# A change to a kernel

A Trainium2 kernel in Tile. Each change is traced through the code before it is run; then its result is given, and at the end why.

## The inputs

From the reference program:

~~~python
kernel_name = 'mk_adj_preln_d4_adj_512_44c83b'
~~~

The reference program's inputs, by name, type and shape:

~~~text
x: float32 [3327, 512]
adj: int32 [3327, 3327]
L0_gnn_W: float32 [512, 512]
L0_gnn_a_src: float32 [8, 64]
L0_gnn_a_dst: float32 [8, 64]
L1_gnn_W: float32 [512, 512]
L1_gnn_a_l: float32 [4, 128]
L1_gnn_a_r: float32 [4, 128]
L2_gnn_W: float32 [512, 512]
L2_gnn_attn: float32 [1024, 1]
L3_gnn_W: float32 [8, 512, 64]
L3_gnn_a: float32 [8, 128]
~~~

## The kernel

This version passes the check below. Parts that the changes do not touch are left out, as marked.

~~~python
import itertools
from contextlib import ExitStack
import concourse.bass as bass
import concourse.tile as tile
from concourse import mybir
from concourse.ap import dram_disjoint_views
from concourse.masks import make_identity
from concourse._compat import with_exitstack
F32 = mybir.dt.float32
U8 = mybir.dt.uint8
BF16 = mybir.dt.bfloat16
I32 = mybir.dt.int32
# ... lines 13 to 15 left out
P = 128
# ... lines 17 to 19 left out
HEADS = [8, 4, 1, 8]
SELF = [True, True, False, False]
ELU = [False, True, True, False]
BANK = 512
# ... lines 24 to 28 left out
ROW = 528
GROUP = 4
# ... lines 31 to 34 left out
def tile_gat_dense(ctx: ExitStack, tc: tile.TileContext, x, adjT, ws, avs, out):
# ... lines 36 to 38 left out
    KC = F // P
    NL = len(HEADS)
    HF = F // 2
    def rows(t):
# ... lines 43 to 45 left out
    def split(n):
        cuts = [(NT * i + n - 1) // n for i in range(n + 1)]
        return [list(range(a, b)) for a, b in zip(cuts, cuts[1:])]
# ... lines 49 to 52 left out
    wpool = ctx.enter_context(tc.tile_pool(name="wpool", bufs=1))
# ... lines 54 to 57 left out
    mpool = ctx.enter_context(tc.tile_pool(name="mpool", bufs=4))
    epool = ctx.enter_context(tc.tile_pool(name="epool", bufs=3))
    work = ctx.enter_context(tc.tile_pool(name="work", bufs=2))
    small = ctx.enter_context(tc.tile_pool(name="small", bufs=4))
    dram = ctx.enter_context(tc.tile_pool(name="dram", bufs=1, space=bass.MemoryType.DRAM))
    ps_o = ctx.enter_context(tc.tile_pool(name="ps_o", bufs=5, space=bass.MemoryType.PSUM))
    ps_t = ctx.enter_context(tc.tile_pool(name="ps_t", bufs=1, space=bass.MemoryType.PSUM))
# ... lines 65 to 71 left out
    loops_d = [dram.tile([rows(t), NT * P], U8, name=f"loops_{t}") for t in range(NT)]
    plain_d = [dram.tile([rows(t), NT * P], U8, name=f"plain_{t}") for t in range(NT)]
    x_d = [[x[t * P:t * P + rows(t), :] for t in range(NT)]]
    for l in range(1, NL):
        x_d.append([dram.tile([rows(t), F], F32, name=f"x_{l}_{t}") for t in range(NT)])
    x_d.append([out[t * P:t * P + rows(t), :] for t in range(NT)])
    def first_mask(t, blks):
        p, c0, wd = rows(t), blks[0] * P, width(blks)
# ... lines 80 to 82 left out
        m = mpool.tile([P, WMAX], U8, name="m")
# ... lines 84 to 102 left out
    def load_mask(l, t, blks):
        p, c0, wd = rows(t), blks[0] * P, width(blks)
        m = mpool.tile([P, WMAX], U8, name="m")
        nc.sync.dma_start(m[:p, :wd], (loops_d if SELF[l] else plain_d)[t][:, c0:c0 + wd])
        return m
    class Layer:
        def __init__(self, l):
            self.l, self.H, self.D = l, HEADS[l], F // HEADS[l]
# ... lines 111 to 133 left out
        def project(self, t, xt):
            l, H, D, p = self.l, self.H, self.D, rows(t)
# ... lines 136 to 141 left out
            rstd = small.tile([P, 1], F32, name="rstd")
            nc.gpsimd.tensor_tensor(rstd[:p], ve[:p], minus_half[:p], OP.pow)
            xn = work.tile([P, F], F32, name="xn")
            nc.vector.tensor_scalar(xn[:p], xt[:p], mv[:p, 0:1], rstd[:p], OP.subtract, OP.mult)
            pt = ps_t.tile([P, KC, P], F32, name="pt")
            for k in range(KC):
                nc.tensor.transpose(pt[:, k, :p], xn[:p, k * P:(k + 1) * P], ident[:p, :p])
            hT = work.tile([P, KC, P], F32, name="hT")
            nc.scalar.activation(hT[:, :, :p], pt[:, :, :p], AF.Relu)
# ... lines 151 to 174 left out
        def targets(self, tiles):
            H = self.H
            n = len(tiles) * H
            flat = work.tile([P, P], F32, name="flat")
            nc.gpsimd.tensor_copy(flat[:, :n].rearrange("p (t h) -> p t h", h=H),
                                  self.ab[:, tiles[0]:tiles[-1] + 1, 0, :H])
            pt = ps_t.tile([P, KC, P], F32, name="pt")
            nc.tensor.transpose(pt[:n, 0, :], flat[:, :n], ident)
            aTs = work.tile([P, P], F32, name="aTs")
            nc.vector.tensor_copy(aTs[:n], pt[:n, 0, :])
            nc.sync.dma_start(self.aT[tiles[0] * H:tiles[0] * H + n, :], aTs[:n])
# ... lines 186 to 211 left out
    def attend(L, blks, heads, per_bank, xs, us, mean, first):
# ... lines 213 to 216 left out
        slots = [every[i:i + per_bank] for i in range(0, len(every), per_bank)]
        po = [ps_o.tile([P, BANK], F32, name="po") for _ in slots]
        where = {hb: (o, i * DV) for o, s in zip(po, slots) for i, hb in enumerate(s)}
# ... lines 220 to 223 left out
        for t in range(NT):
            p = rows(t)
            m = first_mask(t, blks) if first else load_mask(l, t, blks)
            for h, arow in zip(heads, arows):
# ... lines 228 to 231 left out
                if acc is not None:
# ... lines 233 to 245 left out
        if acc is not None:
# ... lines 247 to 250 left out
        for o, slot in zip(po, slots):
            n = len(slot)
            if den1 is not None:
# ... lines 254 to 260 left out
            else:
                for i, (h, b) in enumerate(slot):
                    if h == 0:
                        nc.vector.tensor_scalar(us[b][:rows(b)], den[:rows(b), i:i + 1], 0.0, None, OP.is_equal)
                nc.vector.tensor_scalar_max(rden[:, :n], den, TINY)
                nc.vector.reciprocal(rden[:, :n], rden[:, :n])
            for i, (h, b) in enumerate(slot):
                r = rows(b)
                xc = xs[b][:r, h * D:(h + 1) * D]
                num = o[:r, i * DV:i * DV + D]
                if ELU[l]:
# ... lines 272 to 280 left out
    def load_x(l, t):
        xt = xpool.tile([P, F], F32, name="xt")
        nc.sync.dma_start(xt[:rows(t)], x_d[l][t])
        return xt
    L = Layer(0)
    for tiles in CHUNKS[0]:
        for t in tiles:
            L.project(t, load_x(0, t))
        L.targets(tiles)
    for l in range(NL):
# ... lines 291 to 296 left out
        for ci, blks in enumerate(CHUNKS[l]):
# ... lines 298 to 300 left out
                attend(L, blks, range(h0, h0 + group), per_bank, xs, us, mean, l == 0 and h0 == 0)
            for b in blks:
                r = rows(b)
                if not SELF[l] and not ELU[l]:
                    nc.vector.scalar_tensor_tensor(xs[b][:r], mean[:r], us[b][:r], xs[b][:r], OP.mult, OP.add)
                nc.scalar.dma_start(x_d[l + 1][b], xs[b][:r])
                if nxt is not None and (b < EARLY or b in CHUNKS[l][-1]):
                    nxt.project(b, xs[b])
            if nxt is not None and (blks[-1] < EARLY or blks is CHUNKS[l][-1]):
                nxt.targets(blks)
            elif nxt is not None:
                late.append(blks)
        for blks in late:
            for b in blks:
                if b >= EARLY:
                    nxt.project(b, load_x(l + 1, b))
            nxt.targets(blks)
        L = nxt
def twice(ap, gap):
    return bass.AP(tensor=ap.tensor, offset=ap.offset,
                   ap=[list(ap.ap[0]), [gap, 2], list(ap.ap[-1])])
class Weights:
    def __init__(self, nc, pool, work, l, ws, avs):
        F = ws[l].shape[0]
        HF, KC = F // 2, F // P
        self.l, self.H, self.D = l, HEADS[l], F // HEADS[l]
        self.nc, self.work, self.HF = nc, work, HF
        self.w = pool.tile([P, KC, 2, HF + 8], F32, name="w")
        self.av = pool.tile([P, 2, F], F32, name="av", bufs=1)
        for s in range(2):
            nc.sync.dma_start(self.w[:, :, s, :HF],
                              ws[l][:, s * HF:(s + 1) * HF].rearrange("(k p) n -> p k n", p=P))
            nc.sync.dma_start(self.av[:, s, :], bass.AP(tensor=avs[l].tensor, offset=avs[l].offset + s * F,
                                                        ap=[[0, P], [1, F]]))
        if self.H < 8:
            nc.vector.memset(self.w[:, :, :, HF + self.H:], 0.0)
        self.left = [(s, k) for s in range(2) for k in range(KC)]
    def fold(self):
        if not self.left:
            return
        nc, HF = self.nc, self.HF
        s, k = self.left.pop(0)
        prod = self.work.tile([P, 2 * HF], F32, name="prod", bufs=1)
        nc.vector.tensor_mul(prod.rearrange("p (s n) -> p s n", s=2), self.w[:, k, :, :HF],
                             self.av[:, s, :].rearrange("p (s n) -> p s n", s=2))
        nc.vector.tensor_reduce(self.w[:, k, s, HF:HF + self.H],
                                prod.rearrange("p (h d) -> p h d", d=self.D), AX.X, OP.add)
def centred(nc, xt, small, work):
    st = small.tile([P, nc.vector.BN_STATS_DIM], F32, name="st")
    nc.vector.bn_stats(st, xt)
    mv = small.tile([P, nc.vector.BN_AGGR_DIM], F32, name="mv")
    nc.vector.bn_aggr(mv, st)
    xn = work.tile([P, xt.shape[1]], F32, name="xn")
    nc.vector.tensor_scalar(xn, xt, mv[:, 0:1], None, OP.subtract)
    ve = small.tile([P, 1], F32, name="ve")
# ... lines 356 to 372 stand in the diff
def turned(nc, xn, ident, ps_t):
    KC = xn.shape[1] // P
    pt = ps_t.tile([P, KC, P], F32, name="pt")
    for k in range(KC):
        nc.tensor.transpose(pt[:, k, :], xn[:, k * P:(k + 1) * P], ident)
    return pt
def cut(nc, pt, work):
    hT = work.tile(list(pt.shape), F32, name="hT")
    nc.scalar.activation(hT, pt, AF.Relu)
    return hT
def projected(nc, W, hT, ps_v):
    KC = hT.shape[1]
    HF = KC * P // 2
    pv = ps_v.tile([P, 2, BANK], F32, name="pv")
    for s in range(2):
        for k in range(KC):
            nc.tensor.matmul(pv[:, s, :HF + 8], hT[:, k, :], W.w[:, k, s, :],
                             start=(k == 0), stop=(k == KC - 1))
    return pv
def scaled(nc, pv, rstd, work):
    v = work.tile([P, ROW], F32, name="v", bufs=3)
    nc.scalar.activation(v.rearrange("p (s n) -> p s n", s=2), pv[:, :, :ROW // 2], AF.Copy, scale=rstd)
    return v
def centred_by_scalar(nc, xt, small, work):
    F = xt.shape[1]
    waste = work.tile([P, F], F32, name="waste", bufs=1)
    nm = small.tile([P, 1], F32, name="nm")
    nc.scalar.activation(waste, xt, AF.Copy, scale=-1.0 / F, accum_out=nm)
    xn = work.tile([P, F], F32, name="xn")
    nc.scalar.activation(xn, xt, AF.Identity, bias=nm)
    squares = small.tile([P, 1], F32, name="squares")
    waste = work.tile([P, F], F32, name="waste", bufs=1)
    nc.scalar.activation(waste, xn, AF.Square, accum_out=squares)
    ve = small.tile([P, 1], F32, name="ve")
    nc.scalar.activation(ve, squares, AF.Copy, scale=1.0 / F, bias=EPS)
    return xn, ve
class Slots:
    class Part:
        def __init__(self, pool, name, blocks):
            self.blocks, c = [], 0
            for t0, t1 in blocks:
                k = CAPS[t0] if t0 >= min(DENSE) else 1
                self.blocks.append((t0, t1, k, c))
                c += (t1 - t0) * k
            self.columns = c
            self.idx = pool.tile([P, c], I32, name="idx" + name)
            self.twice = pool.tile([P, c], I32, name="twice" + name)
    def __init__(self, pool, NT):
        self.parts = [self.Part(pool, "a", [(18, NT)]), self.Part(pool, "b", [(1, 18), (0, 1)])]
    def __call__(self, t, k, twice=False, count=1):
        for p in self.parts:
            for t0, t1, n, c in p.blocks:
                if t0 <= t < t1:
                    at = c + (t - t0) * n + k
                    return (p.twice if twice else p.idx)[:, at:at + count]
@with_exitstack
def tile_gat_stack(ctx: ExitStack, tc: tile.TileContext, x, adj, adjT, ws, avs, out):
# ... lines 430 to 436 left out
    dram = ctx.enter_context(tc.tile_pool(name="dram", bufs=1, space=bass.MemoryType.DRAM))
# ... lines 438 to 443 left out
    slots = Slots(const, NT)
# ... lines 445 to 449 left out
    with ExitStack() as c1:
        once = c1.enter_context(tc.tile_pool(name="once", bufs=1))
        wpool = c1.enter_context(tc.tile_pool(name="w0", bufs=1))
        apool = c1.enter_context(tc.tile_pool(name="adj", bufs=3))
        kpool = c1.enter_context(tc.tile_pool(name="key", bufs=3))
        work = c1.enter_context(tc.tile_pool(name="work0", bufs=2))
        small = c1.enter_context(tc.tile_pool(name="small0", bufs=4))
        ps_t = c1.enter_context(tc.tile_pool(name="ps_t0", bufs=1, space=bass.MemoryType.PSUM))
# ... lines 458 to 470 left out
        held = once.tile([P, NT], F32, name="held")
# ... lines 472 to 526 left out
        def rest(t, cand):
            top = small.tile([P, KMAX], F32, name="top")
            pieces, made = [], []
            for r in range(0, KMAX, 8):
                pieces.append(lambda r=r: nc.vector.max(top[:, r:r + 8], cand))
                if r + 8 < KMAX:
                    pieces.append(lambda r=r: nc.vector.match_replace(cand, top[:, r:r + 8], cand, -1.0))
            pieces.append(lambda: counted(t, top))
            pieces.append(lambda: made.append(sorted_in(t)))
# ... lines 536 to 545 left out
        def features(t, vx, xn, ve):
            pv = projected(nc, W, cut(nc, turned(nc, xn, ident, ps_t), work), ps_v)
            rstd = rooted(nc, ve, small, half)
            nc.scalar.activation(vx[:, :ROW].rearrange("p (s n) -> p s n", s=2), pv[:, :, :ROW // 2], AF.Copy,
                                 scale=rstd)
            nc.scalar.activation(vx[:, ROW + F:].rearrange("p (s n) -> p s n", s=2), pv[:, :, ROW // 2 - 8:ROW // 2],
                                 AF.Copy, scale=rstd)
            nc.sync.dma_start(tabx[t * P:(t + 1) * P, :], vx)
        rows = [once.tile([P, 2 * ROW], F32, name=f"vx{i}") for i in range(5)]
        count, pieces, last, normed = None, [], None, None
        with tc.manual_schedule(engines={mybir.EngineType.Pool, mybir.EngineType.DVE}):
            for t in range(NT):
# ... lines 558 to 563 left out
                if t == 1:
                    W = Weights(nc, wpool, work, 0, ws, avs)
# ... lines 566 to 570 left out
                for g in range(SEGS):
                    nc.vector.max(cand[:, g * 8:(g + 1) * 8], key[:, g * SEG:(g + 1) * SEG])
                    if g == SEGS // 2 and last is not None:
                        last()
                        last = None
# ... lines 576 to 579 left out
                if t == 1:
                    while W.left:
                        W.fold()
                if t == 2:
                    own = late_constants()
                if t > 0:
                    last = then
                pieces, then = rest(t, cand)
                vx = rows[t % 5]
                xt = vx[:, ROW:ROW + F]
                nc.scalar.dma_start(xt, x[t * P:(t + 1) * P, :])
                if normed is not None:
# ... lines 592 to 594 left out
            pieces[4:4] = [last]
            for piece in [*pieces, check, then]:
                piece()
        with tc.manual_schedule(engines={mybir.EngineType.Pool, mybir.EngineType.PE,
                                         mybir.EngineType.DVE, mybir.EngineType.Activation}):
            nc.vector.tensor_tensor_scan(base[:, 1:], ones[:, :BINS], count, 0.0, OP.mult, OP.add)
            nc.vector.tensor_mul(o, o, base[:, :BINS].unsqueeze(1).to_broadcast([P, NT, BINS]))
            rank = small.tile([P, NT], F32, name="rank", bufs=1)
            nc.vector.tensor_reduce(rank, o, AX.X, OP.add)
            nc.vector.tensor_add(rank, rank, part)
            nc.sync.dma_start(tabx[:NP, :].rearrange("(t p) c -> p t c", p=P)[:, :, F // 2:F // 2 + 1],
                              rank.unsqueeze(2))
            hi = small.tile([P, NT], F32, name="hi", bufs=1)
            nc.vector.tensor_scalar(hi, rank, 1.0 / P, -(P - 1) / 2.0 / P, OP.mult, OP.add)
            nc.vector.tensor_scalar(hi, hi, ROUND, -ROUND, OP.add, OP.add)
            lo = small.tile([P, NT], F32, name="lo", bufs=1)
            nc.vector.scalar_tensor_tensor(lo, hi, -float(P), rank, OP.mult, OP.add)
            junk = small.tile([P, BINS], F32, name="junk")
            nc.vector.tensor_tensor(junk, base[:, :BINS], limit, OP.is_gt)
            nc.vector.tensor_reduce(wrong[:, 2:3], junk, AX.X, OP.add)
            pn = ps_n.tile([P, BANK], F32, name="pn", bufs=1)
            nc.tensor.matmul(pn[0:1, :3], ones[:, 0:1], wrong, start=True, stop=True)
            worst = small.tile([1, 1], F32, name="worst", bufs=1)
            nc.vector.tensor_reduce(worst, pn[0:1, :3], AX.X, OP.max)
            nc.vector.tensor_copy(bad, worst)
            for i, part_ in enumerate(slots.parts):
                t0, t1 = min(b[0] for b in part_.blocks), max(b[1] for b in part_.blocks)
                high = fixed[:, 304:512] if i == 0 else ps_k.tile([P, BANK], F32, name="high")
                high = high[:, :NT * (t1 - t0)].rearrange("p (t h) -> p t h", h=t1 - t0)
                nc.vector.tensor_tensor(high, ahead[:, t0:t1].unsqueeze(1).to_broadcast([P, NT, t1 - t0]),
                                        hi.unsqueeze(2).to_broadcast([P, NT, t1 - t0]), OP.is_equal)
                n = part_.columns
                if i == 0:
                    (_, _, k, _), = part_.blocks
                    every = once.tile([P, NT, n], F32, name="every")
                    nc.vector.tensor_tensor(every.rearrange("p t (h k) -> p t h k", k=k),
                                            L[:, :, :k].unsqueeze(2).to_broadcast([P, NT, t1 - t0, k]),
                                            high.unsqueeze(3).to_broadcast([P, NT, t1 - t0, k]), OP.mult)
                pi = ps_i.tile([P, BANK], F32, name="pi")
                for t in range(NT):
                    if i == 0:
                        rhs = every[:, t, :]
                        nc.vector.tensor_scalar(low[:, t, :], ahead, lo[:, t:t + 1], None, OP.is_equal)
                    else:
                        rhs = spare[:, t % 2, :]
                        for b0, b1, k, c in part_.blocks:
                            nc.vector.tensor_tensor(
                                rhs[:, c:c + (b1 - b0) * k].rearrange("p (t k) -> p t k", k=k),
                                L[:, t, :k].unsqueeze(1).to_broadcast([P, b1 - b0, k]),
                                high[:, t, b0 - t0:b1 - t0].unsqueeze(2).to_broadcast([P, b1 - b0, k]), OP.mult)
                    nc.tensor.matmul(pi[:, :n], low[:, t, :], rhs, start=(t == 0), stop=(t == NT - 1))
                nc.scalar.activation(part_.idx, pi[:, :n], AF.Copy)
                nc.scalar.activation(part_.twice, pi[:, :n], AF.Copy, scale=2.0)
    with tc.If(nc.values_load(bad[0:1, 0:1]) > 0) as cond:
        tile_gat_dense(tc, x[:N, :], adjT, ws, avs, out)
    with cond.Else():
        tile_gat_lists(tc, x, adj, ws, avs, out, ident, half, slots, L, low, spare, tabx, tabs)
@with_exitstack
def tile_gat_lists(ctx: ExitStack, tc: tile.TileContext, x, adj, ws, avs, out, ident, half, slots, L, low, spare, tabx, tabs):
    nc = tc.nc
# ... lines 655 to 661 stand in the diff
    small = ctx.enter_context(tc.tile_pool(name="small", bufs=4))
    dram = ctx.enter_context(tc.tile_pool(name="dram", bufs=1, space=bass.MemoryType.DRAM))
    before = ctx.enter_context(ExitStack())
    wpool = before.enter_context(tc.tile_pool(name="wpool", bufs=2))
    work = before.enter_context(tc.tile_pool(name="work", bufs=2))
    ps_v = before.enter_context(tc.tile_pool(name="ps_v", bufs=1, space=bass.MemoryType.PSUM))
    xs = [xpool.tile([P, F], F32, name=f"x{t}") for t in range(NT)]
    wide = 3 * P
    found = dram.tile([NP, ND * P // 4], I32, name="found")
    masks = dram.tile([ND // 3, NT, P, wide // 4], I32, name="masks")
    ident_b = spool.tile([P, P], BF16, name="ident_b", bufs=1)
    nc.scalar.activation(ident_b, ident, AF.Copy)
    one, zero = [spool.tile([P, 1], F32, name=n, bufs=1) for n in ("one", "zero")]
    nc.vector.memset(one, 1.0)
    nc.vector.memset(zero, 0.0)
    L, low, spare = [t.rearrange("p a b -> p (a b)") for t in (L, low, spare)]
    def gather(out_, table, which):
        nc.gpsimd.indirect_dma_start(out=out_, out_offset=None, in_=table,
                                     in_offset=bass.IndirectOffsetOnAxis(ap=which, axis=0))
    waiting = []
    def scatter():
        while waiting:
            dst, t, rows = waiting.pop(0)
            nc.gpsimd.indirect_dma_start(out=dst, out_offset=bass.IndirectOffsetOnAxis(ap=slots(t, 0), axis=0),
                                         in_=rows, in_offset=None)
    class Tile:
        def __init__(self, l, t, W):
            self.l, self.t, self.W = l, t, W
            first = GROUP - 1 if l == 0 else GROUP
            self.k0 = [0] + list(range(first, CAPS[t], GROUP))
            self.own = first - 1 if l == 0 else 0
            self.groups = []
        def fetch(self):
            l, t = self.l, self.t
            i = len(self.groups)
            k0 = self.k0[i]
            n = (self.k0 + [CAPS[t]])[i + 1] - k0
            g = gpool.tile([P, GROUP, ROW], F32, name="g")
            for q in range(n):
                if l > 0 and k0 + q == 0:
                    nc.sync.dma_start(g[:, 0, :], tabs[l % 2][t * P:(t + 1) * P, :])
                elif l > 0:
                    gather(g[:, q, :], tabs[l % 2], slots(t, k0 + q))
                elif k0 + q == self.own:
                    gather(g[:, q:q + 2, :].rearrange("p q n -> p (q n)"), tabx, slots(t, 0))
                else:
                    gather(g[:, q, :], tabx.rearrange("r (s n) -> (r s) n", s=2),
                           slots(t, k0 + q + (k0 == 0), twice=True))
            self.groups.append((k0, n, g))
        def scored(self, i):
            H = HEADS[self.l]
            t = self.t
            k0, n, g = self.groups[i]
            if i == 0:
                self.po = pools["o"].tile([P, BANK], F32, name="bank")
# ... lines 717 to 724 left out
            nc.scalar.activation(self.wt[:, k0:k0 + n, :H], z, AF.Exp)
            if self.l == 0:
                ranks = n - (i == 0)
                nc.scalar.activation(slots(t, max(k0, 1), count=ranks), g[:, :ranks, F // 2], AF.Copy)
                if i == 0:
                    nc.scalar.activation(xs[self.t], g[:, n, :F], AF.Copy)
        def group(self, i):
            H, K, wt = HEADS[self.l], CAPS[self.t], self.wt
            D = F // H
            k0, n, g = self.groups[i]
            if H == 1:
                for q in range(n):
                    v = g[:, q, :].rearrange("p (s m) -> p s m", s=2)[:, :, :F // 2]
                    acc = self.po.rearrange("p (s m) -> p s m", s=2)
                    w = wt[:, k0 + q, 0:1]
                    if k0 + q == 0:
# ... lines 741 to 744 left out
            m = pools["m"].tile([P, GROUP, F], F32, name="m")
            for q in range(n):
                v = g[:, q, :].rearrange("p (s m) -> p s m", s=2)[:, :, :F // 2]
                out_ = self.po if k0 + q == 0 else m[:, q, :]
                nc.vector.tensor_tensor(out_.rearrange("p (s h d) -> p s h d", s=2, d=D),
                                        v.rearrange("p s (h d) -> p s h d", d=D),
                                        wt[:, k0 + q, :H].rearrange("p (s h) -> p s h", s=2)
                                        .unsqueeze(3).to_broadcast([P, 2, H // 2, D]), OP.mult)
            for q in range(k0 == 0, n):
                nc.tensor.matmul(self.po, ident, m[:, q, :], start=False, stop=(k0 + q == K - 1),
                                 skip_group_check=True)
        def divisors(self):
            H, K = HEADS[self.l], CAPS[self.t]
            den = self.den = small.tile([P, 8], F32, name="den")
            nc.vector.tensor_reduce(den[:, :H], self.wt[:, :K, :H].rearrange("p k h -> p h k"), AX.X, OP.add)
            nc.vector.tensor_scalar_max(den[:, :H], den[:, :H], TINY)
            nc.vector.reciprocal(den[:, :H], den[:, :H])
        def means(self):
            H, den = HEADS[self.l], self.den
            if H == 1:
                self.y = next(ys)
                nc.vector.tensor_scalar(self.y, self.po, den[:, 0:1], None, OP.mult)
                return
            self.y = self.po
            y = self.y.rearrange("p (h d) -> p h d", h=H)
            nc.vector.tensor_tensor(y, y, den[:, :H].unsqueeze(2).to_broadcast([P, H, F // H]), OP.mult)
        def bent(self):
            if ELU[self.l]:
                neg = work.tile([P, F], F32, name="neg", bufs=1)
                nc.scalar.activation(neg, self.y, AF.Relu, scale=-1.0)
                self.ex = work.tile([P, F], F32, name="ex", bufs=1)
                nc.scalar.activation(self.ex, neg, AF.Exp, scale=-1.0)
        def added(self):
            y, xt = self.y, xs[self.t]
            if ELU[self.l]:
                nc.vector.scalar_tensor_tensor(y, self.ex, -1.0, y, OP.add, OP.max)
            if self.W is None:
                nc.vector.tensor_add(xt, xt, y)
                waiting.append((out_v[self.t], self.t, xt))
                return
            total = small.tile([P, 1], F32, name="total")
            nc.vector.scalar_tensor_tensor(xt, y, 1.0, xt, OP.mult, OP.add, accum_out=total)
            self.nm = small.tile([P, 1], F32, name="nm")
            nc.vector.tensor_scalar(self.nm, total, -1.0 / F, None, OP.mult)
        def centre(self):
            if self.W is not None:
                self.xn = work.tile([P, F], F32, name="xn")
                nc.scalar.activation(self.xn, xs[self.t], AF.Identity, bias=self.nm)
                waste = work.tile([P, F], BF16, name="waste", bufs=1)
                self.squares = small.tile([P, 1], F32, name="squares")
                nc.scalar.activation(waste, self.xn, AF.Square, accum_out=self.squares)
        def root(self):
            if self.W is not None:
                ve = small.tile([P, 1], F32, name="ve")
                nc.vector.tensor_scalar(ve, self.squares, 1.0 / F, EPS, OP.mult, OP.add)
                self.rstd = rooted(nc, ve, small, half if HEADS[self.l] == 1 else None)
        def turn(self):
            if self.W is not None:
                self.pt = turned(nc, self.xn, ident, pools["t"])
        def cut(self):
            if self.W is not None:
                self.hT = cut(nc, self.pt, work)
        def project(self):
            if self.W is not None:
                self.pv = projected(nc, self.W, self.hT, ps_v)
        def rows(self):
            if self.W is not None:
                v = scaled(nc, self.pv, self.rstd, work)
# ... lines 813 to 826 stand in the diff
    class Mask:
        def __init__(self, t):
            self.t, self.k0 = t, [0]
        def fetch(self):
            self.a = low.bitcast(I32)
            gather(self.a, adj, slots(self.t, 0))
        def scored(self, i):
            pass
        def group(self, i):
            self.m = pools["m"].tile([P, GROUP, F], F32, name="m").rearrange("p q n -> p (q n)").bitcast(BF16)[:, :NP]
# ... lines 837 to 843 stand in the diff
        def keep(self, c0, c1):
            def piece():
                u = L.bitcast(U8)[:, c0 * P:c1 * P]
                nc.scalar.activation(u, self.pt[:, :(c1 - c0) * P], AF.Copy)
                n = P // 4
                nc.sync.dma_start(found.rearrange("(j p) c -> p j c", p=P)[:, c0:c1, self.t * n:(self.t + 1) * n],
                                  u.bitcast(I32).rearrange("p (j c) -> p j c", c=n))
            return piece
        def finish(self, s):
            for i, c0 in enumerate(range(0, NT, 7)):
                c1 = min(c0 + 7, NT)
                later(s + 1 + i, "first", self.turn(c0, c1))
                later(s + 1 + i, "last", self.keep(c0, c1))
    class Ranked:
        def __init__(self, j):
            self.j, self.k0 = j, [0]
        def fetch(self):
            n, many = ND * P // 4, low.shape[1] // (ND * P // 4)
            i = self.j % many
            self.rows = low[:, i * n:(i + 1) * n].bitcast(I32)
            gather(self.rows, found, slots(self.j, 0))
        def scored(self, i):
            pass
        finish = scored
        def group(self, i):
            nc.sync.dma_start(masks[:, self.j, :, :].rearrange("s p c -> p s c"),
                              self.rows.rearrange("p (s c) -> p s c", c=wide // 4))
    class Whole(Tile):
        def means(self):
            self.y = low[:, self.t % 3 * F:(self.t % 3 + 1) * F]
            nc.vector.tensor_scalar(self.y, self.po, self.den, None, OP.mult)
    class Wholes:
        def __init__(self, l, W):
            self.l, self.tiles = l, [Whole(l, t, W) for t in range(ND)]
            self.s = pools["e"].tile([P, ND], F32, name="s", bufs=1)
            for t in range(ND):
                nc.sync.dma_start(self.s[:, t:t + 1], tabs[l % 2][t * P:(t + 1) * P, F // 2:F // 2 + 1])
            self.b, self.c, self.mc = [pools["e"].tile([P, NT], F32, name=n, bufs=1) for n in ("b", "c", "mc")]
            self.a = [low[:, 5 * F + p % 2 * wide:5 * F + (p % 2 + 1) * wide] for p in range(ND // 3)]
            self.v, self.e, self.mk, self.r, self.pairs, self.parts = {}, {}, {}, {}, {}, {}
        def targets(self, p):
            pa = pools["t"].tile([P, F // P, P], F32, name="pt")
            for q in range(3):
                nc.tensor.matmul(pa[:, q, :], self.s[:, 3 * p + q:3 * p + q + 1].to_broadcast([P, P]), ident,
                                 start=True, stop=True)
            nc.scalar.activation(self.a[p], pa[:, :3, :], AF.Exp, scale=1.0 - SLOPE)
        def load(self, p, j):
            v = self.v[p, j] = pools["e"].tile([P, ROW], F32, name="ve", bufs=4)
            nc.sync.dma_start(v, tabs[self.l % 2][j * P:(j + 1) * P, :])
            mk = self.mk[p, j] = pools["e"].tile([P, wide], U8, name="mk", bufs=3)
            nc.sync.dma_start(mk.bitcast(I32), masks[p, j])
        def weights(self, p, j):
            if p == ND // 3:
                return
            b, c, mc = [t[:, j:j + 1] for t in (self.b, self.c, self.mc)]
            if p == 0:
# ... lines 900 to 903 left out
            r = self.r[p, j] = pools["o"].tile([P, wide], F32, name="r")
            nc.scalar.activation(r, self.a[p], AF.Relu, scale=b, bias=mc)
        def masked(self, p, j):
            if j % 2 == 0:
                self.two = pools["e"].tile([P, 2, wide], F32, name="em", bufs=3)
# ... lines 909 to 913 left out
        def part(self, p, i):
            if (p, i) not in self.parts:
                self.parts[p, i] = pools["e"].tile([P, 3, wide], F32, name="parts", bufs=2)
# ... lines 917 to 924 left out
        def products(self, p, j):
            e, v = self.e.pop((p, j)), self.v.pop((p, j))
            for q in range(3):
                tl = self.tiles[3 * p + q]
                if j == 0:
                    tl.po = pools["w"].tile([P, BANK], F32, name="whole")
                nc.tensor.matmul(tl.po.rearrange("p (s m) -> p s m", s=2), e[:, q * P:(q + 1) * P],
                                 v.rearrange("p (s m) -> p s m", s=2)[:, :, :F // 2],
                                 start=(j == 0), stop=(j == NT - 1))
        def divisors(self, p):
            self.pd = pools["t"].tile([P, F // P, P], F32, name="pt")
            for q in range(3):
                nc.tensor.matmul(self.pd[:, 0, q:q + 1], self.a[p][:, q * P:(q + 1) * P], one, start=True, stop=True)
        def means(self, p):
            den = small.tile([P, 3], F32, name="den3")
            nc.vector.reciprocal(den, self.pd[:, 0, :3])
            for q in range(3):
                tl = self.tiles[3 * p + q]
                tl.den = den[:, q:q + 1]
                tl.means()
        def place(self, n):
            per = n // (ND // 3)
            for p in range(ND // 3):
                s0 = p * per
                later(s0 - 4 if p else -1, "first", lambda p=p: self.targets(p))
                for j in range(NT):
                    s = s0 + j * (per - 2) // NT
                    later(max(s - 3, -1), "first", lambda p=p, j=j: self.load(p, j))
                    if (p, j) == (0, 0):
                        later(-1, "scored", lambda: self.weights(0, 0))
                    later(s, "first", lambda p=p, j=j: (self.masked(p, j), self.weights(*divmod(p * NT + j + 1, NT))))
                    later(s + 1, "first", lambda p=p, j=j: self.products(p, j))
                    if j % 2:
                        i = j // 2
                        later(s + 1, "first", lambda p=p, i=i: self.paired(p, i))
                        if i % 2 or j == NT - 1:
                            later(s + 2, "last", lambda p=p, i=i: self.added(p, i))
                later(s + 3, "first", lambda p=p: self.divisors(p))
                later(s + 3, "last", lambda p=p: self.means(p))
                for q in range(3):
                    self.tiles[3 * p + q].ends(s + 3 + q)
# ... lines 966 to 973 left out
    class Several:
        def __init__(self, l, n, W):
            self.l, self.n, self.H, self.D = l, n, HEADS[l], F // HEADS[l]
            self.Q = Q = self.H // 2
            self.DV = DV = self.D + 1
            self.tiles = [Tile(l, t, W) for t in range(n)]
            room = Room(low, L, spare, *([pools["e"].tile([P, 8 * BANK], F32, name="room", bufs=1)] if n > 1 else []))
# ... lines 981 to 983 left out
            self.e = [room(Q * n * P).rearrange("p (h c) -> p h c", h=Q) for _ in range(2)]
            self.c, self.b = [room(NT * Q * 2).rearrange("p (j h) -> p j h", j=NT) for _ in range(2)]
            self.vs = [room((Q + (self.H == 8)) * DV) for _ in range(2)]
            self.v = [room(ROW // 2) for _ in range(3)]
            self.mk = [room(n * P // 4).bitcast(U8) for _ in range(3)]
# ... lines 989 to 993 left out
        def begin(self):
# ... lines 995 to 997 left out
            for q in range(self.n):
                for h0 in range(0, self.H, 4):
                    pa = pools["r"].tile([P, self.n, BANK], F32, name="r")[:, 0, :].rearrange("p (h c) -> p h c", c=P)
# ... lines 1001 to 1010 left out
        def weights(self, u):
# ... lines 1012 to 1019 left out
            r = pools["r"].tile([P, self.n, BANK], F32, name="r").rearrange("p a b -> p (a b)")
# ... lines 1021 to 1039 left out
        def products(self, u):
            Q, DV = self.Q, self.DV
            j, e, vs = u % NT, self.e[u % 2], self.vs[u % 2]
            if j == 0:
                self.po = [pools["w"].tile([P, BANK], F32, name="whole") for _ in range(0, self.n * Q, self.per)]
                for o in self.po:
                    nc.tensor.matmul(o, ident, zero.to_broadcast([P, BANK]), start=True, stop=False,
                                     skip_group_check=True)
            for q in range(self.n):
                for h in range(Q):
                    o, o0 = self.where(q, h)
                    dst, mov = o[:, o0:o0 + DV], vs[:, h * DV:(h + 1) * DV]
                    if self.H == 8:
                        dst, mov = twice(dst, self.per * DV - o0), twice(mov, (Q - h) * DV)
                    nc.tensor.matmul(dst, e[:, h, q * P:(q + 1) * P], mov, start=False, stop=(j == NT - 1),
                                     skip_group_check=True)
        def where(self, q, h):
            i = q * self.Q + h
            return self.po[i // self.per], i % self.per * self.DV
        def means(self, i):
            Q, D, DV = self.Q, self.D, self.DV
            for q, tl in enumerate(self.tiles):
                tl.y = self.y[q]
                y = tl.y[:, (1 - i) * (F // 2):(2 - i) * (F // 2)].rearrange("p (h d) -> p h d", d=D)
                h = 0
                while h < Q:
                    o, o0 = self.where(q, h)
                    n = min(Q - h, self.per - o0 // DV)
                    part = o[:, o0:o0 + n * DV].rearrange("p (h d) -> p h d", d=DV)
                    den = small.tile([P, 8], F32, name="den")
                    nc.vector.reciprocal(den[:, :n], part[:, :, D])
                    nc.vector.tensor_tensor(y[:, h:h + n, :], part[:, :, :D],
                                            den[:, :n].unsqueeze(2).to_broadcast([P, n, D]), OP.mult)
                    h += n
        def place(self, s0, s1):
            later(s0 - 1, "first", self.begin)
            for u in range(3):
                later(s0 - 1, "first", lambda u=u: self.load(u))
            later(s0 - 1, "scored", lambda: (self.weights(0), self.features(0)))
            for u in range(2 * NT):
                s = s0 + u * (s1 - s0) // (2 * NT)
                later(s, "first", lambda u=u: self.masked(u))
                later(s, "scored", lambda u=u: (self.weights(u + 1), self.features(u + 1), self.load(u + 3)))
                later(s + 1, "first", lambda u=u: self.products(u))
                if u % NT == NT - 1:
                    later(s + 1, "last", lambda u=u: self.means(u // NT))
            for q in range(self.n):
                self.tiles[q].ends(s + 1 + 2 * q)
    at = {}
    def later(s, place, piece):
        at.setdefault((s, place), []).append(piece)
    out_v = dram_disjoint_views(out, NT)
    ctx.enter_context(tc.manual_schedule(engines={mybir.EngineType.Pool, mybir.EngineType.PE,
                                                  mybir.EngineType.DVE, mybir.EngineType.Activation}))
    order = list(reversed(range(NT)))
    ys = itertools.cycle([low[:, 3 * F:4 * F], low[:, 4 * F:5 * F]])
    W = None
    following = Weights(nc, wpool, work, 1, ws, avs)
    for l in range(NL):
        W, following = following, None
        if l == NL - 1:
            before.close()
# ... lines 1102 to 1107 stand in the diff
            if l < NL - 1:
                pools.update(t=pool("ps_t", 1, **psum))
            if whole:
                pools.update(w=pool("ps_w", 3, **psum), e=pool("epool", 1))
# ... lines 1112 to 1118 stand in the diff
                    if DENSE[l] > 1:
                        pools.update(e=pool("epool", 1))
                    wholes = Several(l, DENSE[l], W)
                    pw = pools["p"].tile([P, BANK], F32, name="pw")
            if not whole:
                for _ in range(2):
                    nc.tensor.matmul(pools["o"].tile([P, BANK], F32, name="bank"), ident,
                                     zero.to_broadcast([P, BANK]), start=True, stop=True)
            if DENSE[l]:
                scores = itertools.cycle([pw[:, :BANK // 2], pw[:, BANK // 2:]])
            else:
# ... lines 1130 to 1135 stand in the diff
                steps[-8:] = [s for i, step in enumerate(steps[-8:]) for s in (step, (Ranked(i), 0))]
                steps += [(Ranked(j), 0) for j in range(8, NT)]
            if whole:
# ... lines 1139 to 1145 stand in the diff
                    for piece in at.pop((s, place), []):
                        piece()
                while fetched < min(len(steps), s + LOOK):
                    steps[fetched][0].fetch()
                    fetched += 1
                do("first")
                if s + 1 < len(steps):
                    steps[s + 1][0].scored(steps[s + 1][1])
                do("scored")
                if 0 <= s < len(steps):
                    tl, i = steps[s]
                    tl.group(i)
                    if i == len(tl.k0) - 1:
                        tl.finish(s)
                do("last")
                if s == 16 and l + 2 < NL:
                    following = Weights(nc, wpool, work, l + 2, ws, avs)
                if l == 0 and s in (0, 1, 2):
                    for _ in range(3):
                        W.fold()
                if s >= 24 and s % 4 == 0 and following is not None:
                    following.fold()
            scatter()
            assert not at
def kernel(x, adj, L0_gnn_W, L0_gnn_a_src, L0_gnn_a_dst, L1_gnn_W, L1_gnn_a_l, L1_gnn_a_r, L2_gnn_W,
           L2_gnn_attn, L3_gnn_W, L3_gnn_a):
    import numpy as np
    import concourse.bacc as bacc
    from concourse.bass_utils import run_bass_kernel_spmd
    def pair(a, b):
        return np.ascontiguousarray(np.stack([np.asarray(a).reshape(-1), np.asarray(b).reshape(-1)]))
    W0, W3 = np.asarray(L0_gnn_W), np.asarray(L3_gnn_W)
    a2, a3 = np.asarray(L2_gnn_attn), np.asarray(L3_gnn_a)
    F, d3 = W0.shape[1], W3.shape[2]
    N = np.asarray(x).shape[0]
    pad = -N % P
    lists = np.pad(np.asarray(adj), ((0, pad), (0, pad)))
    lists[N:, N:] = np.eye(pad, dtype=lists.dtype)
    arrays = {
        "x": np.pad(np.asarray(x), ((0, pad), (0, 0))),
        "adj": lists,
        "adjT": np.ascontiguousarray(np.asarray(adj).T),
        "w0": np.ascontiguousarray(W0.T),
        "w1": np.asarray(L1_gnn_W),
        "w2": np.asarray(L2_gnn_W),
        "w3": np.ascontiguousarray(W3.transpose(1, 0, 2)).reshape(F, -1),
        "a0": pair(L0_gnn_a_src, L0_gnn_a_dst),
        "a1": pair(L1_gnn_a_l, L1_gnn_a_r),
        "a2": pair(a2[:F], a2[F:]),
        "a3": pair(a3[:, :d3], a3[:, d3:]),
    }
    arrays = {f"in_{k}": np.ascontiguousarray(v) for k, v in arrays.items()}
    nc = bacc.Bacc("TRN2", target_bir_lowering=False, num_devices=1)
    aps = {k: nc.dram_tensor(k, v.shape, mybir.dt.from_np(v.dtype), kind="ExternalInput").ap()
           for k, v in arrays.items()}
# ... lines 1201 to 1206 left out
~~~

## The check

Each version is built for the chip and then run in the instruction-level simulator with its race detector on. The run must end, and the outputs must be finite and agree with the reference within bounds. A version can fail by a data race, a semaphore race, a deadlock, NaN or inf, wrong values, a read of memory that it has not written, or a refusal by the build. The simulator fills memory that was never written with NaN and refuses most reads of bytes that still belong to an earlier tile. Tile gives a tile its slot at its first write; tiles of one tag take their slots in the order in which the code first writes them, while other ready work may be reordered; a deadlock over slots is found when the kernel is built.

## Change 1, to the kernel above

~~~diff
--- before.py
+++ after.py
@@ -356,17 +356,18 @@
     nc.vector.tensor_scalar_add(ve, mv[:, 1:2], EPS)
     return xn, ve
 def rooted(nc, ve, small, half=None):
-    rstd = small.tile([P, 1], F32, name="rstd")
     if half is not None:
+        rstd = small.tile([P, 1], F32, name="root")
         nc.gpsimd.tensor_tensor(rstd, ve, half, OP.pow)
         return rstd
+    rstd = small.tile([P, 1], F32, name="rstd")
     hv = small.tile([P, 1], F32, name="hv")
     nc.vector.tensor_scalar(hv, ve, -0.5, None, OP.mult)
     nc.vector.tensor_scalar(rstd.bitcast(I32), ve.bitcast(I32), -0.5, float(0x5F3759DF), OP.mult, OP.add)
-    for _ in range(3):
+    for i in range(3):
         q = small.tile([P, 1], F32, name="q")
         nc.vector.tensor_scalar(q, rstd, rstd, hv, OP.mult, OP.mult)
-        r2 = small.tile([P, 1], F32, name="rstd")
+        r2 = small.tile([P, 1], F32, name="root" if i == 2 else "rstd")
         nc.vector.tensor_scalar(r2, q, 1.5, rstd, OP.add, OP.mult)
         rstd = r2
     return rstd
@@ -655,7 +656,7 @@
     NP, F = x.shape
     NT = NP // P
     NL = len(HEADS)
-    LOOK = 7
+    LOOK = 5
     xpool = ctx.enter_context(tc.tile_pool(name="xpool", bufs=1))
     gpool = ctx.enter_context(tc.tile_pool(name="gpool", bufs=LOOK))
     spool = ctx.enter_context(tc.tile_pool(name="spool", bufs=2))
@@ -813,14 +814,22 @@
                 nc.sync.dma_start(tabs[(self.l + 1) % 2][self.t * P:(self.t + 1) * P, :], v)
         def ends(self, s):
             b = s + 1 if ELU[self.l] else s
+            cut, project, rows = (0, 1, 2) if HEADS[self.l] == 1 else (2, 3, 6)
+            e = b + 2
+            while any(e <= b1 and a1 <= e + cut for a1, b1 in turning) or \
+                    any(e + project < b1 and a1 < e + rows for a1, b1 in projecting):
+                e += 1
+            if self.W is not None:
+                turning.append((e, e + cut))
+                projecting.append((e + project, e + rows))
             for d, place, piece in [(s + 1, "scored", self.bent), (b, "last", self.added),
                                     (b + 1, "scored", self.centre), (b + 1, "last", self.root),
-                                    (b + 2, "first", self.turn), (b + 2, "last", self.cut),
-                                    (b + 3, "last", self.project), (b + 5 - (HEADS[self.l] == 1), "scored", self.rows),
-                                    (b + 5, "last", scatter)]:
+                                    (e, "first", self.turn), (e + cut, "last", self.cut),
+                                    (e + project, "last", self.project), (e + rows, "scored", self.rows),
+                                    (e + rows + 1, "last", scatter)]:
                 later(d, place, piece)
         def finish(self, s):
-            a = s if HEADS[self.l] == 1 else s + 2
+            a = s if HEADS[self.l] == 1 else s + min(4, self.after)
             later(s, "last", self.divisors)
             later(a, "last", self.means)
             self.ends(a)
@@ -837,7 +846,7 @@
             nc.scalar.activation(self.m, self.a, AF.Copy)
         def turn(self, c0, c1):
             def piece():
-                self.pt = pools["t"].tile([P, 8 * P], BF16, name="pt")
+                self.pt = pools["t"].tile([P, 8 * P], BF16, name="pm")
                 for c in range(c0, c1):
                     nc.tensor.transpose(self.pt[:, (c - c0) * P:(c - c0 + 1) * P], self.m[:, c * P:(c + 1) * P], ident_b)
             return piece
@@ -1102,6 +1111,7 @@
         with ExitStack() as c2:
             def pool(name, bufs, **kw):
                 return c2.enter_context(tc.tile_pool(name=f"{name}{l}", bufs=bufs, **kw))
+            turning, projecting = [], []
             psum = dict(space=bass.MemoryType.PSUM)
             whole = HEADS[l] == 1
             pools = {"o": pool("ps_o", 1 if whole else 2, **psum)}
@@ -1112,7 +1122,7 @@
                 wholes = Wholes(l, W)
                 pw = L[:, :BANK]
             else:
-                pools.update(m=pool("mpool", 3))
+                pools.update(m=pool("mpool", 5))
                 pools.update(p=pool("ps_p", 1 if DENSE[l] else 2, **psum))
                 if DENSE[l]:
                     pools.update(w=pool("ps_w", l // 3 + 1, **psum), r=pool("ps_r", 1, **psum))
@@ -1130,6 +1140,8 @@
                 scores = itertools.cycle([pools["p"].tile([P, BANK], F32, name="pw") for _ in range(2)])
             tiles = [Tile(l, t, W) for t in order if t >= DENSE[l]]
             steps = [(tl, i) for tl in tiles for i in range(len(tl.k0))]
+            for tl, after in zip(tiles, tiles[1:] + tiles[-1:]):
+                tl.after = len(after.k0)
             if l == 0:
                 for t in range(ND):
                     steps.insert(18 + 10 * t, (Mask(t), 0))
@@ -1139,7 +1151,7 @@
                 wholes.place(len(steps) - 8)
             elif DENSE[l]:
                 wholes.place(0, len(steps) - 8)
-            at_end = len(steps) + 12
+            at_end = len(steps) + 30
             fetched = 0
             for s in range(-1, at_end):
                 def do(place):
~~~

### Trace

1. The hunks, in order.
 - `rooted`: the final [P,1] result moves to tag "root"; intermediates stay on "rstd". Pool `small`, 4 slots per tag.
 - `LOOK` 7 to 5: `gpool` bufs and the prefetch depth.
 - `ends`: `turn`, `cut`, `project`, `rows` and `scatter` get steps from a search over `turning` and `projecting`. Touches `pt`, `hT`, `pv`, `xn`, "root".
 - `finish`: for H above 1, `a` becomes `s + min(4, self.after)`. Touches PSUM tag "bank" (`po`).
 - `Mask.turn`: tag "pt" becomes "pm" in `ps_t`.
 - New lists `turning, projecting` per layer.
 - `mpool` bufs 3 to 5.
 - `tl.after` is the group count of the following tile.
 - `at_end` 12 to 30 extra steps.

2. `rooted`. Without `half`, four results are made: the initial "rstd", i=0 and i=1 on "rstd", i=2 on "root". Each is written before it is read, and each "rstd" is dead within three instructions. With `half`, the only tile is "root", written by the Pool `pow`. Four slots hold the chain; "root" then lives until `rows`. The lifetime is taken up in step 8.

3. SBUF space. `g` is 4*528*4 = 8448 bytes, so two fewer slots free 16896. `m` is 4*512*4 = 8192 bytes, so two more take 16384. The extra "root" slots of [P,1] add about 4*32 = 128. The net is about -384 bytes in layers with `mpool`, and less in layer 2. No growth.

4. `LOOK`. At step s, `fetched < s + LOOK` reaches step s+4, so tiles s..s+4 are live in five slots. At s=-1 it fetches 0..3. At s=0 it adds 4. A middle trip, s=20, fetches 24 into the slot of 19, whose readers, `scored(19)` and `group(19)`, were issued earlier. `Mask.fetch` reuses `low`, but masks are inserted 10 steps apart and the fetch leads by at most 4, so the earlier mask's copy is already issued. This holds.

5. PSUM banks in layer 0. `pm` is 8*128*2 = 2048 bytes, one bank. Layer 0's `Tile` reads `tabx` while `Several` and `Wholes` read `tabs`, so layer 0 is taken to have no dense tiles. Then: `ps_v` 2, `ps_o` 2, `ps_p` 2, "pt" 1, "pm" 1, which is exactly 8. `pm` alternates `turn` at "first" with `keep` at "last" of the same step, so one slot is enough. Only masks use "pm", and masks enter under `if l == 0`. Closed.

6. `mpool` with five slots. A mask's `m` is held through its `turn` pieces over several steps, and the ordinary groups use the others. More slots only relax the former order.

7. The search in `ends` for H above 1. With cut=2, project=3, rows=6, a first tile at e=10 holds `pt` over 10..12 and `pv` from "last" of 13 to "scored" of 16. The next tile must satisfy e > 12, so e=13. Its project is at "last" of 16, after `rows` at "scored" of 16. `hT` is written at 12 and read at 13. Pieces of one buffer are never interleaved. For H = 1, (0,1,2) by position gives cut=0, project=1, rows=2: `pt` is turned and cut in one step, and e's are at least one apart, with project at "last" of e+1 and the former's rows at "scored" of e+2. The projecting test `e+1 < b1 and a1 < e+2` spaces e by at least one as well: e1=10 gives (11,12), while e=11 gives 12 < 12, false. Thus consecutive steps are allowed.

8. Can `xn` (2 slots) or "root" (4 slots) run out when e is pushed? With three steps between tiles, natural e values are three apart and nothing is pushed. "root" lives from b+1 to b+8, so three are live. In layer 2 three wholes end at s+3, s+4, s+5 and get consecutive e's, so they are not pushed among themselves; a sparse tile that meets one may be pushed behind them. Its exact steps depend on the left-out `CAPS`. This stays possible, not shown.

9. `finish`, against the two "bank" slots. Is `po` of tile n released before tile n+2 first writes its own? Let tile n end at step s. Where no inserted mask or `Ranked` step falls between, tile n+1 takes steps s+1..s+after, and tile n+2 starts at s+after+1. Its first write is in `group`: `out_ = self.po if k0 + q == 0 else m[:, q, :]`, a DVE `tensor_tensor`, run before `do("last")` of that step.

10. Layer 0 and layer 3, no ELU: with after=3, a=s+3, and `added` is at "last" of s+3, while n+2 starts at s+4. With after=4, it is s+4 against s+5. The `min` keeps exactly this order.

11. Layer 1, H=4 and ELU true. `means` sets `self.y = self.po`, and `added` writes and reads `y` by `scalar_tensor_tensor` on DVE. Here `b = s + 1 if ELU[self.l] else s`, so `added` falls at "last" of a+1.
 - after=3: a=s+3, `added` at "last" of s+4; tile n+2's `group` is in s+4, earlier.
 - after=4: a=s+4, `added` at "last" of s+5; tile n+2's `group` is in s+5, earlier.
 - after=5: a=s+4, `added` at "last" of s+5; n+2 starts at s+6, in time.
 The former `s + 2` put `added` at s+3, which was in time for after=3.

12. What follows for after of at most 4? Both instructions are on DVE, and `manual_schedule` lists `EngineType.DVE`, so the written order stands. The new `po` write needs a slot; one is held by tile n+1, whose own tail is later still, the other by tile n until its `added`, which stands behind the write on the same engine. In that written order the write cannot be overtaken. That is a cycle over slots.

13. Is after at most 4 reached? In layer 1 `k0` is `[0] + range(4, CAPS[t], 4)`, so it means `CAPS[t]` of 16 or less for a sparse tile. `CAPS` is left out. Printed hints: part "b" needs 17*CAPS[1] + CAPS[0] columns within a 512-column bank, so `CAPS[1]` is below about 30. The order runs from the high t, and the blocks from 18 up are a separate block from 1..17, presumably with a smaller cap. A `min` against 4 does anything only where a following tile has under four groups, and layer 1's count never exceeds layer 0's for the same cap. The cycle is likely but not certain.

14. `at_end`: the longest unpushed chain is s+4+1+2+7 = s+14, within 30, so `assert not at` has margin.

15. Weighing. Space, banks, prefetch and names close. The slot cycle on "bank" in layer 1 is met first, at build, when sparse tiles have four groups or fewer; the `xn` slots are a weaker risk of the same kind. If the caps are 17 or more, the version would most likely pass. The forecast is a deadlock over PSUM slots.

Verdict before the run: it deadlocks (chance of passing: 36 in 100).

### Result

The version deadlocked.

~~~text
DeadlockException: Deadlock detected!
Tile bank_34738 (needed by I-34789, InstTensorTensor from kernel.py::750) is waiting for a slot of tag 'bank' (without tag= or offset=, a tile's tag is its name) of pool 'ps_o1' (bufs=2); all of that tag's slots are held by bank_34549, bank_34641.
Tile g_34801 (needed by I-34804, InstDMACopy from kernel.py::680) is waiting for a slot of tag 'g' (without tag= or offset=, a tile's tag is its name) of pool 'gpool' (bufs=5); all of that tag's slots are held by g_34629, g_34668, g_34695, g_34732, g_34758.
If the tiles on a line above must be live at the same time, raise bufs= for their tag or give some of them another tag.
  line 1214, in kernel: with tile.TileContext(nc) as tc:
~~~

## Trying a fix

Steps 11 and 12 found this. `bank_34738` is the third tile's `po` in `ps_o1`, blocked in `group`; `bank_34549` awaits its later-written `added`. The `g_34801` line follows from the blocked `group`. The release must come one step earlier under ELU, in `finish`.

~~~diff
--- before.py
+++ after.py
@@ -830,5 +830,5 @@
                 later(d, place, piece)
         def finish(self, s):
-            a = s if HEADS[self.l] == 1 else s + min(4, self.after)
+            a = s if HEADS[self.l] == 1 else s + min(4, self.after - ELU[self.l])
             later(s, "last", self.divisors)
             later(a, "last", self.means)
~~~

With after=3 or 4 in layer 1, `added` now stands at "last" of s+3 or s+4, one step before the third tile's `group`. From after=5 on it stays at s+5, in time. Layers without ELU keep their steps, and no buffer grows. What remains is the two-slot `xn` where a dense tile's tail pushes a sparse tile's `turn`, which the first deadlock may have hidden; that is the smaller weight. Chance of passing: 77 in 100.

The patched version passed the check.

The run confirms that the wait on 'bank' is gone and that no `xn` wait followed; the patched version was not run on a chip. The patch cures the fault. It gives up one step of the delayed tail in layer 1 where `self.after` is 3 or 4, which for 3 restores the starting kernel's step. The other hunks passed together and were not tested singly.

## Why change 1 failed

The rule is that tile n's last use of `po` must be written before the first write of tile n+2, since `ps_o1` has two slots and both are DVE work in manual order. The slot count comes from the message and the order from the code. Before the change, `s + 2` ended the use at step s+3 under ELU, ahead of that write in s+4 or later for followers of three or more groups.

On a chip. The build stops while the instructions are being ordered, so no program exists and nothing reaches a chip.

The trace in hindsight. Steps 11 and 12 decided it and hold. Step 13 rested on the left-out `CAPS` and said "likely but not certain"; the deadlock settles that a layer 1 tile had few enough groups. Step 5 took layer 0 to have no dense tiles, a guess on left-out lines.

Step 7's test covers only `turning` and `projecting`; it leaves out that `Wholes` also writes "pt" in `targets` and `divisors`. Step 8's doubt about `xn` and "root" under a pushed e is not in the message, and the patched version passed with that search kept.

To carry over. When a change delays the release of a rotating PSUM tile, compare the step of its last use, including any extra ELU step, with the step at which the tile one full rotation later is first written, for every group count that the follower can have. Where both stand on one engine in manual order and the tag's other slots are still held, the last use must be written first.
